# A change to a kernel

A Trainium2 kernel in raw Bass. Each change is traced through the code before it is run; then its result is given, and at the end why.

## The inputs

The reference program's inputs, by name, type and shape:

~~~text
x: float32 [128, 128, 384]
adj: bool [128, 128, 128]
L0_gnn_Wq: float32 [384, 384]
L0_gnn_bq: float32 [384]
L0_gnn_Wk: float32 [384, 384]
L0_gnn_bk: float32 [384]
L0_gnn_Wv: float32 [384, 384]
L0_gnn_bv: float32 [384]
L0_gnn_Wf: float32 [384, 384]
L0_gnn_bf: float32 [384]
L1_gnn_Wq: float32 [384, 384]
L1_gnn_bq: float32 [384]
L1_gnn_Wk: float32 [384, 384]
L1_gnn_bk: float32 [384]
L1_gnn_Wv: float32 [384, 384]
L1_gnn_bv: float32 [384]
L1_gnn_Wf: float32 [384, 384]
L1_gnn_bf: float32 [384]
~~~

## The kernel

This version passes the check below. Parts that the changes do not touch are left out, as marked.

~~~python
from contextlib import ExitStack
import numpy as np
import concourse.bass as bass
from concourse import mybir
F32 = mybir.dt.float32
F16 = mybir.dt.float16
U8 = mybir.dt.uint8
I32 = mybir.dt.int32
ALU = mybir.AluOpType
ACT = mybir.ActivationFunctionType
AX_X = mybir.AxisListType.X
P = 128
EPS = 1e-5
NEG = 9000000000000000.0
LAYERS = 2
def build(nc, x, adj, layers, out):
    GRAPHS, NODES, H = x.shape
    HEADS = 6
    DH = H // HEADS
    KT = H // P
    PER = 4
    TOK = PER * NODES
    GROUPS = GRAPHS // PER
    PAIRS = HEADS // 2
    assert NODES == P and GROUPS % 2 == 0
    HS = 4.0
    PROJ_TOP = 2.0 ** 12
    OUT_TOP = 2.0 ** 8
    LEAST = 2.0 ** -20
    FIRST, LAST = -1, LAYERS * GROUPS
    AHEAD = 4
    X_BUFFERS = 7
    V_SLOTS = 10
    CONSTS = 4
    CHUNKS = 2 * KT
    SQ = 32
    QUADS = P // SQ
    RUN = KT * SQ
    P_RUN = HEADS * SQ
    PIECES = (((0, 1), (2, 3)), ((4, 5), (6, 7, 8)), ((9, 10), (11, 12)), ((13, 14), (15, 16, 17)))
    QK_BANKS = 2
    def exists(t):
        return 0 <= t <= LAST - 1
    def unit_no(t):
        return min(t, LAST)
    def layer_of(t):
        return 0 if t < AHEAD else 1 if t >= LAST - AHEAD else (t - AHEAD + 1) % 2
    def group_of(t):
        if t < AHEAD:
            return t
        if t >= LAST - AHEAD:
            return t - LAST + GROUPS
        return (t - AHEAD) // 2 if layer_of(t) else (t + AHEAD - 1) // 2
    def first_layer_slot(group):
        return group if group < AHEAD else 2 * group - AHEAD + 1
    def chunks_done(i, part):
        return [p // KT for p in PIECES[i][part] if p % KT == KT - 1]
    def unit_count(t, each=1, plus=0):
        return each * unit_no(t) + plus
    def group_count(t, each=1, plus=0):
        return each * group_of(t) + plus
    def adj_count(t):
        return 16 * (unit_no(t) // 2 + 1)
    def x_count(group):
        return 16 * (group // X_BUFFERS + 1)
    def wait(eng, sem, value):
        if value > 0:
            eng.wait_ge(sem, value)
    def graph_at(t, i, steps):
        return t + (i + steps) // PER, (i + steps) % PER
    def pair_at(t, i):
        return [] if i % 2 else [graph_at(t, i, -5), graph_at(t, i, -4)]
    A, B = LAST - 2, LAST - 1
    HALVED = 2
    def halved(t):
        return HALVED <= t < A - 1
    def halved_count(t, i):
        return PER * (t - HALVED) + i + 1
    SPARE = [(GROUPS - AHEAD - 1 - k) % X_BUFFERS for k in range(2)]
    def over_slots(slot):
        for t in range(1, A):
            slot(t)
    with ExitStack() as ctx:
        def sb(name, shape, dt):
            return ctx.enter_context(nc.sbuf_tensor(name, shape, dt))
        def bank(name):
            return ctx.enter_context(nc.psum_tensor(name, [P, 512], F32))
        def sem(name):
            return ctx.enter_context(nc.semaphore(name))
        NAMES = ("q", "k", "v", "f")
        p_half = [sb(f"p_half{k}", [P, KT, 2 * H], F16) for k in range(2)]
        w_raw = [[sb(f"w{n}_raw{l}", [P, KT, H], F32)[:, :, :] if l or j >= 2 else p_half[j][:, :, :].bitcast(F32)
                  for j, n in enumerate(NAMES)] for l in range(LAYERS)]
        w_hi = [[sb(f"w{n}_hi{l}", [P, KT, H], F16) for n in NAMES] for l in range(LAYERS)]
        w_lo = [[sb(f"w{n}_lo{l}", [P, KT, H], F16) for n in NAMES] for l in range(LAYERS)]
# ... lines 96 to 115 left out
        both = sb("both", [P, 2], F32)
# ... lines 117 to 121 left out
        x_tile = [sb(f"x_tile{b}", [P, PER, H], F32) for b in range(X_BUFFERS)]
        adj_u8 = [sb(f"adj_u8_{b}", [P, PER, NODES], U8) for b in range(2)]
        mask = [sb(f"mask{b}", [P, PER, NODES], F32) for b in range(2)]
        stats = [sb(f"stats{k}", [P, 6], F32) for k in range(2)]
        mean_var = [sb(f"mean_var{k}", [P, 2], F32) for k in range(2)]
# ... lines 127 to 129 left out
        h = [sb(f"h{k}", [P, H], F32) for k in range(2)]
        h_blocks = [sb(f"h_blocks{k}", [P, QUADS, RUN], F32) for k in range(2)]
        h_moved = [sb(f"h_moved{k}", [P, QUADS, RUN], F32) for k in range(2)]
        p_blocks = [sb(f"p_blocks{k}", [P, QUADS, P_RUN], F32) for k in range(2)]
        p_moved = [sb(f"p_moved{k}", [P, QUADS, P_RUN], F32) for k in range(2)]
        v_bias_wide = x_tile[X_BUFFERS - 1][:, 0, :].rearrange("p (c k) -> p c k", c=KT)
        f_bias_raw = x_tile[X_BUFFERS - 1][0:1, 1, :]
        h_dram = nc.dram_tensor("h_dram", (PER, QUADS, SQ, QUADS, RUN), F32, kind="Internal").ap()
        p_dram = nc.dram_tensor("p_dram", (PER, QUADS, SQ, QUADS, P_RUN), F32, kind="Internal").ap()
# ... lines 139 to 142 left out
        v = sb("v", [P, V_SLOTS, H], F32)
        probs = [sb(f"probs{k}", [P, HEADS, NODES], F32) for k in range(2)]
        row_min = [sb(f"row_min{k}", [P, HEADS], F32) for k in range(2)]
        row_sum = [sb(f"row_sum{k}", [P, HEADS], F32) for k in range(2)]
        row_rcp = [sb(f"row_rcp{k}", [P, HEADS], F32) for k in range(2)]
        ct_hi = [sb(f"ct_hi{k}", [P, KT, NODES], F16) for k in range(2)]
        ct_lo = [sb(f"ct_lo{k}", [P, KT, NODES], F16) for k in range(2)]
        ps_scores = [bank(f"ps_scores{k}") for k in range(4)]
        ps_shared = [bank("ps_shared0"), bank("ps_shared1")]
        ps_qk = [bank(f"ps_qk{k}") for k in range(QK_BANKS)]
        CAST_ORDER = (2, 0, 1, 3)
# ... lines 154 to 160 left out
        setup_chain = sem("setup_chain")
        biases_turned = sem("biases_turned")
        largest_found = sem("largest_found")
        largest_turned = sem("largest_turned")
        peaks_set = sem("peaks_set")
        largest_shared = sem("largest_shared")
        largest_taken = sem("largest_taken")
        value_turned = sem("value_turned")
        value_peak_set = sem("value_peak_set")
        value_shared = sem("value_shared")
        w_scales_set = sem("w_scales_set")
        scales_set = sem("scales_set")
        w_hi_set = sem("w_hi_set")
        weights_scaled = sem("weights_scaled")
        weights_set = sem("weights_set")
        next_weights_set = sem("next_weights_set")
        v_bias_spread = sem("v_bias_spread")
        out_bias_summed = sem("out_bias_summed")
        out_bias_set = sem("out_bias_set")
        mask_set = sem("mask_set")
        stats_found = sem("stats_found")
        mean_found = sem("mean_found")
        var_ready = sem("var_ready")
        rstd_ready = sem("rstd_ready")
        norm_ready = sem("norm_ready")
        h_ready = sem("h_ready")
        res_ready = sem("res_ready")
        first_turned = sem("first_turned")
        first_set = sem("first_set")
        h_blocked = sem("h_blocked")
        h_kept = [sem(f"h_kept{i}") for i in range(PER)]
        h_back = [sem(f"h_back{i}") for i in range(PER)]
        ht_hi_set = sem("ht_hi_set")
        ht_set = sem("ht_set")
        v_projected = sem("v_projected")
        v_hi_set = sem("v_hi_set")
        v_set = sem("v_set")
        qk_projected = sem("qk_projected")
        qk_hi_set = sem("qk_hi_set")
        qk_set = sem("qk_set")
        scored = sem("scored")
        masked = sem("masked")
        exp_done = sem("exp_done")
        rcp_ready = sem("rcp_ready")
        probs_ready = sem("probs_ready")
        p_blocked = sem("p_blocked")
        p_kept = [sem(f"p_kept{i}") for i in range(PER)]
        p_back = [sem(f"p_back{i}") for i in range(PER)]
        p_hi_set = sem("p_hi_set")
        p_set = sem("p_set")
        ctx_summed = sem("ctx_summed")
        ct_hi_set = sem("ct_hi_set")
        ct_set = sem("ct_set")
        out_summed = sem("out_summed")
        out_added = sem("out_added")
        stored = [sem(f"stored{i}") for i in range(PER)]
        def x_of(t):
            return x_tile[group_of(t) % X_BUFFERS]
        def probs_of(t, i):
            if t == B:
                tile = x_tile[SPARE[i // 2]][:, 2 * (i % 2):2 * (i % 2) + 2, :]
                return tile.rearrange("p a (s k) -> p (a s) k", k=NODES)
            return probs[i % 2][:, :, :]
        def score_bank(i, odd):
            return ps_scores[2 * (i % 2) + odd]
        def ctx_bank(i):
            return ps_shared[i % 2]
        def out_bank(i):
            return ps_shared[i % 2]
        def v_bank(t, i):
            return ps_qk[i % 2] if t == B else ps_shared[1 - i % 2] if t == 0 else ps_shared[1] if t == 1 else ps_shared[i % 2]
        def v_of(t, i):
            return v[:, (PER * t + i) % V_SLOTS, :]
        def v_part(t, i, part):
            return v_of(t, i).bitcast(F16)[:, part * H:(part + 1) * H]
        def p_part(i, part):
            return p_half[i % 2][:, part, :]
        def small_bank(l):
            return (ps_scores[3], ps_shared[0])[l]
        def first_bank(i):
            return (ps_qk[0], ps_qk[1], ps_scores[0], ps_scores[1])[i]
        def sum_bank(l):
            return (ps_scores[2], ps_shared[0])[l]
        ps_value = small_bank(0)
        def p_back_tile(t, i):
            if t < HALVED and i >= 2:
                return p_half[i % 2][:, 0:2, :].rearrange("p a n -> p (a n)").bitcast(F32).rearrange("p (a n) -> p a n", a=QUADS)
            return p_moved[i % 2][:, :, :]
        def moved_in_order(tile):
            return tile[:, :, :].rearrange("p a (c k) -> p c a k", c=KT)
        def in_order(view):
            return view.rearrange("p c (a k) -> p c a k", a=QUADS)
        def head_of(s):
            return 2 * (s % PAIRS) + s // PAIRS
        block = ctx.enter_context(nc.Block())
        @block.sync
        def _(sp):
            def load_x(t, i):
                graph = group_count(t, PER, i)
                g = group_of(t)
                if g == X_BUFFERS - 1:
                    sp.wait_ge(out_bias_summed, LAYERS)
                if g >= X_BUFFERS:
                    wait(sp, stored[i], group_count(t, 16, 16 * (1 - X_BUFFERS)))
                sp.dma_start(x_of(t)[:, i, :], x[graph:graph + 1, :, :].rearrange("b n d -> n (b d)")
                             ).then_inc(x_loaded[g % X_BUFFERS][i], 16)
            def load_adj(t):
                first = group_count(t, PER)
                if unit_no(t) >= 2:
                    wait(sp, mask_set, unit_count(t, 1, -1))
                sp.dma_start(adj_u8[unit_no(t) % 2][:, :, :],
                             adj[first:first + PER, :, :].rearrange("b q k -> q b k")
                             ).then_inc(adj_loaded[unit_no(t) % 2], 16)
            def load_biases(l):
                for j, b in enumerate(("bq", "bk", "bv")):
                    sp.dma_start(bias_rows[l][j * KT:(j + 1) * KT, :], layers[l][b].rearrange("(c p) -> c p", p=P)
                                 ).then_inc(b_loaded[l], 16)
            def load_weight(l, j):
                sp.dma_start(w_raw[l][j][:, :, :], layers[l]["W" + NAMES[j]].rearrange("(c p) n -> p c n", p=P)
                             ).then_inc(w_loaded[l][j], 16)
            def load_out_bias(l):
                wait(sp, out_bias_summed, l)
                sp.dma_start(f_bias_raw[:, :], layers[l]["bf"].rearrange("(a n) -> a n", a=1)).then_inc(f_loaded, 16)
            def keep_blocks(t, i, blocked, blocks, dram, kept, back):
                wait(sp, back[i], unit_count(t, 16 * QUADS))
                wait(sp, blocked, unit_count(t, PER, i + 1))
                sp.dma_start(dram[i, :, :, :, :].rearrange("a r b n -> (a r) b n"), blocks[i % 2][:, :, :]
                             ).then_inc(kept[i], 16)
            def bring_back(t, i, dram, moved, kept, back):
                wait(sp, kept[i], unit_count(t, 16, 16))
                for quad in range(QUADS):
                    sp.dma_start(moved[quad * SQ:(quad + 1) * SQ, :, :],
                                 dram[i, :, :, quad, :].rearrange("a r n -> r a n")).then_inc(back[i], 16)
            def keep_probs(t, i):
                keep_blocks(t, i, p_blocked, p_blocks, p_dram, p_kept, p_back)
            def bring_probs(t, i):
                du, di = graph_at(t, i, -2)
                eu, ei = graph_at(t, i, -4)
                if halved(du):
                    sp.wait_ge(p_set, halved_count(du, di))
                elif t >= A - 1:
                    sp.wait_ge(ctx_summed, unit_count(t, PER, i - 1))
                elif exists(eu):
                    sp.wait_ge(ctx_summed, unit_count(eu, PER, ei + 1))
                elif i >= 2:
                    sp.wait_ge(weights_set, CAST_ORDER.index(1) + 1)
                bring_back(t, i, p_dram, p_back_tile(t, i), p_kept, p_back)
            def keep_h(t, i):
                keep_blocks(t - 1, i, h_blocked, h_blocks, h_dram, h_kept, h_back)
            def bring_h(t, i):
                wait(sp, ht_set, unit_count(t - 1, PER, i - 1))
                bring_back(t - 1, i, h_dram, h_moved[i % 2], h_kept, h_back)
            def store(t, i):
                graph = group_count(t, PER, i)
                sp.wait_ge(out_added, unit_count(t, PER, i + 1))
                sp.dma_start(out[graph:graph + 1, :, :].rearrange("b n d -> n (b d)"),
                             x_of(t)[:, i, :]).then_inc(stored[i], 16)
            def slot(t):
                for i in range(PER):
                    pu, pi = graph_at(t, i, -2)
                    hu, hi = graph_at(t, i, 9)
                    su, si = graph_at(t, i, -6)
                    if exists(pu):
                        keep_probs(pu, pi)
                    if exists(hu):
                        keep_h(hu, hi)
                    if exists(su) and layer_of(su) == 1:
                        store(su, si)
                    if i == 0 and exists(t + 2):
                        load_adj(t + 2)
                    if exists(t + 4) and layer_of(t + 4) == 0:
                        load_x(t + 4, i)
                    if exists(pu):
                        bring_probs(pu, pi)
                    if exists(hu):
                        bring_h(hu, hi)
# ... lines 337 to 429 left out
        def _(pool):
            def norm(t, i):
                done = unit_count(t, PER, i + 1)
                wait(pool, h_ready, unit_count(t, PER, i - 1))
                wait(pool, mean_found, done)
                nc.gpsimd.tensor_scalar(var_eps[i % 2][:, :], mean_var[i % 2][:, 1:2], EPS, HS ** -2, ALU.add,
                                        ALU.mult).then_inc(var_ready, 1)
                pool.wait_ge(var_ready, done)
                nc.gpsimd.tensor_tensor(rstd[i % 2][:, :], var_eps[i % 2][:, :], minus_half[:, :], ALU.pow).then_inc(rstd_ready, 1)
                wait(pool, rstd_ready, done)
                nc.gpsimd.tensor_scalar(shift[i % 2][:, :], mean_var[i % 2][:, 0:1], rstd[i % 2][:, :], -1.0, ALU.mult,
                                        ALU.mult).then_inc(norm_ready, 1)
            def add_out_bias(t, i):
                l = layer_of(t)
                xs = x_of(t)[:, i, :]
                pool.wait_ge(h_ready, unit_count(t, PER, i + 1))
                if unit_no(t) <= AHEAD and i == 0:
                    pool.wait_ge(out_bias_set, l + 1)
                nc.gpsimd.tensor_tensor(xs, xs, out_bias[l][:, :], ALU.add).then_inc(res_ready, 1)
            def scale_probs(t, i):
                pool.wait_ge(rcp_ready, unit_count(t, PER, i + 1))
                nc.gpsimd.tensor_tensor(probs_of(t, i), probs_of(t, i),
                                        row_rcp[i % 2][:, :].rearrange("p (a o) -> p a o", o=1)
                                        .to_broadcast([P, HEADS, NODES]), ALU.mult).then_inc(probs_ready, 1)
            def h_lo(t, i):
                b, rows = unit_no(t) % 2, slice(i * NODES, (i + 1) * NODES)
                pool.wait_ge(ht_hi_set, unit_count(t, PER, i + 1))
                nc.gpsimd.tensor_tensor(in_order(ht_lo[b][:, :, rows]), moved_in_order(h_moved[i % 2]),
                                        in_order(ht_hi[b][:, :, rows]), ALU.subtract).then_inc(ht_set, 1)
            def next_weights_lo(j):
                pool.wait_ge(w_hi_set, 4 + CAST_ORDER.index(j) + 1)
                nc.gpsimd.tensor_tensor(w_lo[1][j][:, :, :], w_raw[1][j][:, :, :], w_hi[1][j][:, :, :], ALU.subtract
                                        ).then_inc(next_weights_set, 1)
            def p_lo(t, i):
                pool.wait_ge(p_hi_set, halved_count(t, i))
                nc.gpsimd.tensor_tensor(p_part(i, 1), p_moved[i % 2][:, :, :].rearrange("p a n -> p (a n)"), p_part(i, 0),
                                        ALU.subtract).then_inc(p_set, 1)
            def slot(t):
                for i in range(PER):
                    nu, ni = graph_at(t, i, 10)
                    hu, hi = graph_at(t, i, 8)
                    pu, pi = graph_at(t, i, -1)
                    lu, li = graph_at(t, i, -3)
                    if exists(nu):
                        norm(nu, ni)
                    if exists(t + 1):
                        add_out_bias(t + 1, i)
                    if exists(pu):
                        scale_probs(pu, pi)
                    if halved(lu):
                        p_lo(lu, li)
                    if exists(hu):
                        h_lo(hu, hi)
                    if t == 1:
                        next_weights_lo(CAST_ORDER[i])
# ... lines 485 to 536 left out
        def _(pe):
            def turn_largest(l):
                pe.wait_ge(largest_found, 5 * (l + 1))
                pe.transpose(small_bank(l)[0:6, H:H + P], largest[:, :], ident[:, :]).then_inc(largest_turned, 1)
            def turn_biases(l):
                pe.wait_ge(b_loaded[l], 48)
                if l == 1:
                    pe.wait_ge(v_set, PER)
                pe.transpose(small_bank(l)[:, H:H + 3 * KT], bias_rows[l][:, :], ident[0:3 * KT, 0:3 * KT]
                             ).then_inc(biases_turned, 1)
            def turn_value_peak():
                pe.wait_ge(largest_found, 1)
                pe.transpose(ps_value[0:1, 0:P], largest[:, 2:3], ident[:, :]).then_inc(value_turned, 1)
            def share_value_peak():
                pe.wait_ge(value_peak_set, 1)
                pe.matmul(ps_value[:, P:P + 1], ones[0:1, :], value_peak[:, :], start=True, stop=True
                          ).then_inc(value_shared, 1)
            def share_largest(l):
                pe.wait_ge(peaks_set, l + 1)
                pe.matmul(small_bank(l)[:, H:H + 6], ones[0:6, :], peaks[:, :], start=True, stop=True).then_inc(largest_shared, 1)
            def sum_out_bias(l):
                pe.wait_ge(v_bias_spread, l + 1)
                pe.wait_ge(w_loaded[l][3], 16)
                pe.wait_ge(f_loaded, 16 * (l + 1))
                if l == 1:
                    pe.wait_ge(largest_taken, 2)
                acc = sum_bank(l)[:, 0:H]
                for c in range(KT):
                    pe.matmul(acc, v_bias_wide[:, c, :], w_raw[l][3][:, c, :], start=(c == 0), stop=False)
                pe.matmul(acc, ones[0:1, :], f_bias_raw[0:1, :], start=False, stop=True).then_inc(out_bias_summed, 1)
            def three(acc, a_hi, a_lo, b_hi, b_lo, first=True, last=True):
                pe.matmul(acc, a_hi, b_hi, start=first, stop=False)
                pe.matmul(acc, a_hi, b_lo, start=False, stop=False)
                return pe.matmul(acc, a_lo, b_hi, start=False, stop=last)
            def keep_busy(products):
                for _ in range(products):
                    pe.matmul(ps_shared[0][:, :], idle_work[:, 0:P], idle_work[:, :], start=True, stop=True)
            def turn_first(i):
                pe.wait_ge(h_ready, i + 1)
                for c in range(KT):
                    mm = pe.transpose(first_bank(i)[:, c * P:(c + 1) * P], h[i % 2][:, c * P:(c + 1) * P], ident[:, :])
                mm.then_inc(first_turned, 1)
            def weights_split(l, j):
                pe.wait_ge((weights_set, next_weights_set)[l], CAST_ORDER.index(j) + 1)
            def h_split(t, graphs):
                if t == 0:
                    pe.wait_ge(first_set, graphs)
                else:
                    pe.wait_ge(ht_set, unit_count(t - 1, PER, graphs))
            def project_v(t, i):
                b, l = unit_no(t) % 2, layer_of(t)
                h_split(t, i + 1)
                if unit_no(t) <= AHEAD and i == 0:
                    weights_split(l, 2)
                cu, ci = graph_at(t, i, -8)
                ou, oi = graph_at(t, i, -10)
                if t == B:
                    pe.wait_ge(qk_set, unit_count(B, CHUNKS, CHUNKS - 1 + min(i, 1)))
                    if i >= 2:
                        pe.wait_ge(v_set, unit_count(t, PER, i - 1))
                elif t == 1:
                    pe.wait_ge(v_set, unit_count(t, PER, i if i else -1))
                elif i % 2 == 0 and exists(cu):
                    pe.wait_ge(ct_set, unit_count(cu, PER, ci + 1))
                elif i % 2 and exists(ou):
                    pe.wait_ge(out_added, unit_count(ou, PER, oi + 1))
                elif t == 2:
                    pe.wait_ge(v_set, unit_count(t, PER))
                else:
                    wait(pe, v_set, unit_count(t, PER, i - 1))
                rows = slice(i * NODES, (i + 1) * NODES)
                for c in range(KT):
                    mm = three(v_bank(t, i)[:, 0:H], ht_hi[b][:, c, rows], ht_lo[b][:, c, rows], w_hi[l][2][:, c, :],
                               w_lo[l][2][:, c, :], c == 0, c == KT - 1)
                mm.then_inc(v_projected, 1)
            def project_qk(t, piece):
                b, l = unit_no(t) % 2, layer_of(t)
                chunk, c = piece // KT, piece % KT
                if piece == 0:
                    h_split(t, PER)
                if c == 0 and chunk % KT == 0 and unit_no(t) <= AHEAD:
                    weights_split(l, chunk // KT)
                if c == 0:
                    wait(pe, qk_set, unit_count(t, CHUNKS, chunk - QK_BANKS + 1))
                which, cols = chunk // KT, slice((chunk % KT) * P, (chunk % KT + 1) * P)
                mm = three(ps_qk[chunk % QK_BANKS][:, :], w_hi[l][which][:, c, cols],
                           w_lo[l][which][:, c, cols], ht_hi[b][:, c, :], ht_lo[b][:, c, :], c == 0, c == KT - 1)
                if c == KT - 1:
                    mm.then_inc(qk_projected, 1)
            def apply_probs(t, i):
                vu, vi = graph_at(t, i, 8)
                if i % 2 and vu < B:
                    pe.wait_ge(v_set, unit_count(vu, PER, vi + 1))
                else:
                    wait(pe, out_added, unit_count(t, PER, i - 1))
                    pe.wait_ge(v_set, unit_count(t, PER, i + 1))
                if (t, i) == (0, 0):
                    pe.wait_ge(largest_taken, LAYERS)
                    pe.wait_ge(out_bias_set, LAYERS)
                if halved(t):
                    pe.wait_ge(p_set, halved_count(t, i))
                    terms = [(v_part(t, i, a), p_part(i, b)) for a, b in ((0, 0), (1, 0), (0, 1))]
                else:
                    pe.wait_ge(p_back[i], unit_count(t, 16 * QUADS, 16 * QUADS))
                    terms = [(v_of(t, i), p_back_tile(t, i).rearrange("p a n -> p (a n)"))]
                for c in range(PAIRS):
                    for k, (values, turned) in enumerate(terms):
                        turned = turned.rearrange("p (a s k) -> p s a k", a=QUADS, s=HEADS)
                        for odd in range(2):
                            hd = 2 * c + odd
                            mm = pe.matmul(ctx_bank(i)[odd * DH:(odd + 1) * DH, c * P:(c + 1) * P],
                                           values[:, hd * DH:(hd + 1) * DH], turned[:, odd * PAIRS + c, :, :],
                                           start=k == 0, stop=k == len(terms) - 1)
                mm.then_inc(ctx_summed, 1)
            def score(t, i):
                b = unit_no(t) % 2
                if i == 0:
                    pe.wait_ge(qk_set, unit_count(t, CHUNKS, CHUNKS))
                if (t, i) == (0, 0):
                    pe.wait_ge(scales_set, 1)
                    pe.wait_ge(out_bias_set, 1)
                wait(pe, masked, unit_count(t, PER, i - 1))
                cols = slice(i * NODES, (i + 1) * NODES)
                for c in range(PAIRS):
                    for q, k, first, last in ((qk_hi, qk_hi, True, False), (qk_hi, qk_lo, False, False),
                                              (qk_lo, qk_hi, False, True)):
                        for odd in range(2):
                            rows = slice(odd * DH, (odd + 1) * DH)
                            mm = pe.matmul(score_bank(i, odd)[:, c * P:(c + 1) * P], q[b][rows, c, cols],
                                           k[b][rows, KT + c, cols], start=first, stop=last)
                mm.then_inc(scored, 1)
            def output(t, i):
                l = layer_of(t)
                vu, vi = graph_at(t, i, 8)
                if i % 2 == 0 and vu < B:
                    pe.wait_ge(v_set, unit_count(vu, PER, vi + 1))
                pe.wait_ge(ct_set, unit_count(t, PER, i + 1))
                if unit_no(t) <= AHEAD and i == 0:
                    weights_split(l, 3)
                for c in range(KT):
                    mm = three(out_bank(i)[:, 0:H], ct_hi[i % 2][:, c, :], ct_lo[i % 2][:, c, :], w_hi[l][3][:, c, :],
                               w_lo[l][3][:, c, :], c == 0, c == KT - 1)
                mm.then_inc(out_summed, 1)
            def slot(t):
                for i in range(PER):
                    ou, oi = graph_at(t, i, -5)
                    if exists(t) and i % 2 == 0:
                        score(t, i)
                        score(t, i + 1)
                    for pu, pi in pair_at(t, i):
                        if exists(pu):
                            apply_probs(pu, pi)
                    if exists(t + 1):
                        for piece in PIECES[i][0] + PIECES[i][1]:
                            project_qk(t + 1, piece)
                    if exists(t + 1):
                        project_v(t + 1, i)
                    if exists(ou):
                        output(ou, oi)
            def last_units():
                score(A, 0)
                apply_probs(A - 2, 3)
                project_qk(B, 0)
                score(A, 1)
                project_qk(B, 1)
                project_qk(B, 2)
                output(A - 2, 3)
                score(A, 2)
                for piece in range(3, 6):
                    project_qk(B, piece)
                apply_probs(A - 1, 0)
                apply_probs(A - 1, 1)
                score(A, 3)
                for piece in range(6, 14):
                    project_qk(B, piece)
                output(A - 1, 0)
                output(A - 1, 1)
                for piece in range(14, 16):
                    project_qk(B, piece)
                apply_probs(A - 1, 2)
                apply_probs(A - 1, 3)
                for piece in range(16, 18):
                    project_qk(B, piece)
                output(A - 1, 2)
                score(B, 0)
                score(B, 1)
                output(A - 1, 3)
                score(B, 2)
                score(B, 3)
                apply_probs(A, 0)
                apply_probs(A, 1)
                project_v(B, 0)
                output(A, 0)
                output(A, 1)
                apply_probs(A, 2)
                apply_probs(A, 3)
                project_v(B, 1)
                output(A, 2)
                output(A, 3)
                project_v(B, 2)
                apply_probs(B, 0)
# ... lines 738 to 767 left out
            project_v(1, 1)
            score(0, 0)
            score(0, 1)
            for piece in range(6):
                project_qk(1, piece)
            project_v(1, 2)
            score(0, 2)
            score(0, 3)
            turn_biases(1)
            project_qk(1, 6)
# ... lines 778 to 790 left out
        def _(act):
            def weights_hi(l, j):
                act.wait_ge(w_scales_set, 3 if l else 1 if j == 2 else 2)
                if l == 1:
                    if j == 3:
                        act.wait_ge(out_bias_summed, LAYERS)
                    nc.scalar.activation(w_raw[1][j][:, :, :], w_raw[1][j][:, :, :], ACT.Copy,
                                         scale=w_scale[1][:, j:j + 1]).then_inc(weights_scaled, 1)
                    act.wait_ge(weights_scaled, CAST_ORDER.index(j) + 1)
                    nc.scalar.activation(w_hi[1][j][:, :, :], w_raw[1][j][:, :, :], ACT.Copy).then_inc(w_hi_set, 1)
                    return
                nc.scalar.activation(w_hi[l][j][:, :, :], w_raw[l][j][:, :, :], ACT.Copy,
                                     scale=w_scale[l][:, j:j + 1]).then_inc(w_hi_set, 1)
            def relu(t, i):
                if 2 <= PER * t + i < PER + 2:
                    act.wait_ge(first_turned, PER * t + i - 1)
                elif t >= 1:
                    act.wait_ge(h_blocked, unit_count(t - 1, PER, i - 1))
                act.wait_ge(norm_ready, unit_count(t, PER, i + 1))
                xs = x_of(t)[:, i, :]
                nc.scalar.activation(h[i % 2][:, :], xs, ACT.Relu, bias=shift[i % 2][:, :],
                                     scale=rstd[i % 2][:, :]).then_inc(h_ready, 1)
            def h_hi(t, i):
                b, rows = unit_no(t) % 2, slice(i * NODES, (i + 1) * NODES)
                if i == 0:
                    wait(act, qk_projected, unit_count(t - 2, CHUNKS, CHUNKS))
                if t == 0:
                    act.wait_ge(first_turned, i + 1)
                    nc.scalar.activation(ht_hi[0][:, :, rows], first_bank(i)[:, 0:H].rearrange("p (c k) -> p c k", c=KT),
                                         ACT.Copy).then_inc(ht_hi_set, 1)
                    return
                act.wait_ge(h_back[i], unit_count(t - 1, 16 * QUADS, 16 * QUADS))
                nc.scalar.activation(in_order(ht_hi[b][:, :, rows]), moved_in_order(h_moved[i % 2]), ACT.Copy
                                     ).then_inc(ht_hi_set, 1)
            def v_out(t, i):
                wait(act, ctx_summed, unit_count(t, PER, i + 1 - V_SLOTS))
                act.wait_ge(v_projected, unit_count(t, PER, i + 1))
                if halved(t):
                    nc.scalar.activation(v_part(t, i, 0), v_bank(t, i)[:, 0:H], ACT.Copy).then_inc(v_hi_set, 1)
                    return
                if t == A - 1 and i == 0:
                    act.wait_ge(v_set, unit_count(t, PER))
                nc.scalar.activation(v_of(t, i), v_bank(t, i)[:, 0:H], ACT.Copy).then_inc(v_set, 1)
            def p_hi(t, i):
                act.wait_ge(p_back[i], unit_count(t, 16 * QUADS, 16 * QUADS))
                act.wait_ge(ctx_summed, unit_count(t, PER, i - 1))
                nc.scalar.activation(p_part(i, 0), p_moved[i % 2][:, :, :].rearrange("p a n -> p (a n)"), ACT.Copy
                                     ).then_inc(p_hi_set, 1)
            def qk_hi_out(t, chunk):
                b = unit_no(t) % 2
                if t in (0, AHEAD) and chunk == 0:
                    act.wait_ge(scales_set, layer_of(t) + 1)
                act.wait_ge(qk_projected, unit_count(t, CHUNKS, chunk + 1))
                nc.scalar.activation(qk_hi[b][:, chunk, :], ps_qk[chunk % QK_BANKS][:, :], ACT.Identity,
                                     bias=qk_bias[layer_of(t)][:, chunk // KT, chunk % KT:chunk % KT + 1]
                                     ).then_inc(qk_hi_set, 1)
            def ctx_hi(t, i):
                wait(act, out_summed, unit_count(t, PER, i - 1))
                act.wait_ge(ctx_summed, unit_count(t, PER, i + 1))
                nc.scalar.activation(ct_hi[i % 2][:, :, :], ctx_bank(i)[:, 0:H].rearrange("p (c k) -> p c k", c=KT),
                                     ACT.Copy).then_inc(ct_hi_set, 1)
            def exp(t, i):
                wait(act, rcp_ready, unit_count(t, PER, i - 1))
                act.wait_ge(masked, unit_count(t, PER, i + 1))
                tile = probs_of(t, i)
                for s in range(HEADS):
                    ins = nc.scalar.activation(tile[:, s, :], tile[:, s, :], ACT.Exp,
                                               bias=row_min[i % 2][:, s:s + 1], scale=-1.0,
                                               accum_out=row_sum[i % 2][:, s:s + 1])
                ins.then_inc(exp_done, 1)
            def make_mask(t):
                b, l = unit_no(t) % 2, layer_of(t)
                if t in (0, AHEAD):
                    act.wait_ge(scales_set, l + 1)
                act.wait_ge(adj_loaded[b], adj_count(t))
                nc.scalar.activation(mask[b][:, :, :], adj_u8[b][:, :, :], ACT.Identity,
                                     bias=mask_shift[l][:, :], scale=mask_scale[l][:, :]).then_inc(mask_set, 1)
            def slot(t):
                for i in range(PER):
                    nu, ni = graph_at(t, i, 10)
                    pu, pi = graph_at(t, i, -1)
                    hu, hi = graph_at(t, i, 8)
                    if exists(pu):
                        exp(pu, pi)
                    if t == 1:
                        weights_hi(1, CAST_ORDER[i])
                    for cu, ci in pair_at(t, i):
                        if exists(cu):
                            ctx_hi(cu, ci)
                    lu, li = graph_at(t, i, -3)
                    if halved(lu):
                        p_hi(lu, li)
                    if exists(t + 1):
                        for chunk in chunks_done(i, 0):
                            qk_hi_out(t + 1, chunk)
                    if exists(nu):
                        relu(nu, ni)
                    if exists(hu):
                        h_hi(hu, hi)
                    if exists(t + 1):
                        if i == 2:
                            make_mask(t + 1)
                        for chunk in chunks_done(i, 1):
                            qk_hi_out(t + 1, chunk)
                        v_out(t + 1, i)
# ... lines 896 to 986 left out
        def _(dve):
            chained = [0]
            def then(instruction):
                chained[0] += 1
                instruction.then_inc(setup_chain, 1)
                dve.wait_ge(setup_chain, chained[0])
            def take_biases(l):
                dve.wait_ge(biases_turned, l + 1)
                then(nc.vector.tensor_copy(bias_raw[l][:, :], small_bank(l)[:, H:H + 3 * KT]))
            def spread_v_bias(l):
                wait(dve, out_bias_summed, l)
                for c in range(KT):
                    ins = nc.vector.tensor_scalar(v_bias_wide[:, c, :], ones[:, :], v_bias_raw[l][:, c:c + 1], None,
                                                  ALU.mult)
                ins.then_inc(v_bias_spread, 1)
            def find_largest_bias(l):
                nc.vector.tensor_reduce(largest[:, 4:6], qk_bias_raw[l], AX_X, ALU.max,
                                        apply_absolute_value=True).then_inc(largest_found, 1)
            def find_largest(l, j):
                dve.wait_ge(w_loaded[l][j], 16)
                nc.vector.tensor_reduce(largest[:, j:j + 1], w_raw[l][j][:, :, :].rearrange("p c n -> p (c n)"),
                                        AX_X, ALU.max, apply_absolute_value=True).then_inc(largest_found, 1)
            def find_value_peak():
                dve.wait_ge(value_turned, 1)
                nc.vector.tensor_reduce(value_peak[:, :], ps_value[0:1, 0:P], AX_X, ALU.max).then_inc(value_peak_set, 1)
            def find_value_scale():
                dve.wait_ge(value_shared, 1)
                then(nc.vector.tensor_scalar(bound[:, 2:3], ps_value[:, P:P + 1], float(H), LEAST, ALU.mult, ALU.max))
                then(nc.vector.tensor_scalar(power[:, 2:3].bitcast(I32), bound[:, 2:3].bitcast(I32), 0x7F800000, None,
                                             ALU.bitwise_and))
                then(nc.vector.reciprocal(inverse[:, 2:3], power[:, 2:3]))
                nc.vector.tensor_scalar(w_scale[0][:, 2:3], inverse[:, 2:3], PROJ_TOP, None, ALU.mult
                                        ).then_inc(w_scales_set, 1)
            def first_lo(i):
                rows = slice(i * NODES, (i + 1) * NODES)
                dve.wait_ge(ht_hi_set, i + 1)
                nc.vector.tensor_tensor(ht_lo[0][:, :, rows], first_bank(i)[:, 0:H].rearrange("p (c k) -> p c k", c=KT),
                                        ht_hi[0][:, :, rows], ALU.subtract).then_inc(first_set, 1)
            def find_peaks(l):
                dve.wait_ge(largest_turned, l + 1)
                then(nc.vector.tensor_reduce(peak[:, :], small_bank(l)[0:6, H:H + P], AX_X, ALU.max))
                nc.vector.tensor_scalar(peaks[:, :], ident[0:6, 0:6], peak[:, :], None, ALU.mult).then_inc(peaks_set, 1)
            def take_largest(l):
                dve.wait_ge(largest_shared, l + 1)
                nc.vector.tensor_copy(largest_all[:, :], small_bank(l)[:, H:H + 6]).then_inc(largest_taken, 1)
            def find_scales(l):
                dve.wait_ge(largest_taken, l + 1)
                then(nc.vector.tensor_scalar(bound[:, 0:3], largest_all[:, 0:3], float(H), LEAST, ALU.mult, ALU.max))
                nc.vector.tensor_scalar(bound[:, 3:4], largest_all[:, 3:4], LEAST, None, ALU.max)
                then(nc.vector.tensor_tensor(bound[:, 0:2], bound[:, 0:2], largest_all[:, 4:6], ALU.add))
                then(nc.vector.tensor_scalar(power[:, :].bitcast(I32), bound[:, :].bitcast(I32), 0x7F800000, None,
                                             ALU.bitwise_and))
                then(nc.vector.reciprocal(inverse[:, :], power[:, :]))
                nc.vector.tensor_scalar(w_scale[l][:, 0:2 + l], inverse[:, 0:2 + l], PROJ_TOP, None, ALU.mult)
                nc.vector.tensor_scalar(w_scale[l][:, 3:4], inverse[:, 3:4], OUT_TOP, None, ALU.mult
                                        ).then_inc(w_scales_set, 1)
            def find_other_scales(l):
# ... lines 1044 to 1047 left out
                then(nc.vector.tensor_scalar(minus_scale[l][:, :], both[:, 0:1],
                                             -float(DH) ** -0.5 / (PROJ_TOP * HS) ** 2, None, ALU.mult))
                then(nc.vector.reciprocal(exp_inverse[:, :], minus_scale[l][:, :]))
                nc.vector.tensor_scalar(mask_scale[l][:, :], exp_inverse[:, :], -NEG, None, ALU.mult)
# ... lines 1052 to 1056 left out
            def weights_lo(j):
                dve.wait_ge(w_hi_set, CAST_ORDER.index(j) + 1)
                nc.vector.scalar_tensor_tensor(out=w_lo[0][j][:, :, :], in0=w_raw[0][j][:, :, :],
                                               scalar=w_scale[0][:, j:j + 1], in1=w_hi[0][j][:, :, :],
                                               op0=ALU.mult, op1=ALU.subtract).then_inc(weights_set, 1)
            def keep_out_bias(l):
                dve.wait_ge(out_bias_summed, l + 1)
                nc.vector.tensor_copy(out_bias[l][:, :], sum_bank(l)[:, 0:H]).then_inc(out_bias_set, 1)
            def statistics(t, i):
                done = unit_count(t, PER, i + 1)
                g = group_of(t)
                wait(dve, norm_ready, unit_count(t, PER, i - 1))
                if layer_of(t) == 0:
                    dve.wait_ge(x_loaded[g % X_BUFFERS][i], x_count(g))
                if layer_of(t) == 1:
                    dve.wait_ge(out_added, unit_count(first_layer_slot(g), PER, i + 1))
                xs = x_of(t)[:, i, :]
                nc.vector.bn_stats(stats[i % 2][:, :], xs).then_inc(stats_found, 1)
                wait(dve, stats_found, done)
                nc.vector.bn_aggr(mean_var[i % 2][:, :], stats[i % 2][:, :]).then_inc(mean_found, 1)
            def turn_blocks(out, view, cols):
                return nc.vector.transpose(out.rearrange("p b (c k) -> p b c k", c=cols),
                                           view.rearrange("p (c b r) -> p b c r", c=cols, b=QUADS))
            def h_turn(t, i):
                du, di = graph_at(t, i, -2)
                if du >= 1:
                    dve.wait_ge(h_kept[di], unit_count(du - 1, 16, 16))
                wait(dve, h_ready, unit_count(t, PER, i + 1))
                turn_blocks(h_blocks[i % 2][:, :, :], h[i % 2][:, :], KT).then_inc(h_blocked, 1)
            def probs_turn(t, i):
                du, di = graph_at(t, i, -2)
                if exists(du):
                    wait(dve, p_kept[di], unit_count(du, 16, 16))
                wait(dve, probs_ready, unit_count(t, PER, i + 1))
                turn_blocks(p_blocks[i % 2][:, :, :], probs_of(t, i).rearrange("p a k -> p (a k)"), HEADS
                            ).then_inc(p_blocked, 1)
            def invert_sums(t, i):
                wait(dve, exp_done, unit_count(t, PER, i + 1))
                wait(dve, probs_ready, unit_count(t, PER, i - 1))
                nc.vector.reciprocal(row_rcp[i % 2][:, :], row_sum[i % 2][:, :]).then_inc(rcp_ready, 1)
            def v_lo(t, i):
                dve.wait_ge(v_hi_set, halved_count(t, i))
                nc.vector.tensor_tensor(v_part(t, i, 1), v_bank(t, i)[:, 0:H], v_part(t, i, 0), ALU.subtract
                                        ).then_inc(v_set, 1)
            def ctx_lo(t, i):
                dve.wait_ge(ct_hi_set, unit_count(t, PER, i + 1))
                nc.vector.tensor_tensor(ct_lo[i % 2][:, :, :], ctx_bank(i)[:, 0:H].rearrange("p (c k) -> p c k", c=KT),
                                        ct_hi[i % 2][:, :, :], ALU.subtract).then_inc(ct_set, 1)
            def qk_lo_out(t, chunk):
                b = unit_no(t) % 2
                dve.wait_ge(qk_hi_set, unit_count(t, CHUNKS, chunk + 1))
                nc.vector.scalar_tensor_tensor(
                    out=qk_lo[b][:, chunk, :], in0=ps_qk[chunk % QK_BANKS][:, :],
                    scalar=qk_bias[layer_of(t)][:, chunk // KT, chunk % KT:chunk % KT + 1],
                    in1=qk_hi[b][:, chunk, :], op0=ALU.add, op1=ALU.subtract).then_inc(qk_set, 1)
            def mask_and_min(t, i):
                b = unit_no(t) % 2
                if i == 0:
                    wait(dve, mask_set, unit_count(t, 1, 1))
                if t < B:
                    wait(dve, p_blocked, unit_count(t, PER, i - 1))
                else:
                    for k in range(2 * (i % 2), 2 * (i % 2) + 2):
                        dve.wait_ge(stored[k], 16 * (GROUPS - AHEAD - i // 2))
                    dve.wait_ge(exp_done, unit_count(t, PER, i - 1))
                wait(dve, scored, unit_count(t, PER, i + 1))
                tile = probs_of(t, i)
                for s in range(HEADS):
                    ins = nc.vector.tensor_tensor_reduce(
                        tile[:, s, :], score_bank(i, s // PAIRS)[:, (s % PAIRS) * P:(s % PAIRS + 1) * P],
                        mask[b][:, i, :], minus_scale[layer_of(t)][:, :], 3.0e38, ALU.add, ALU.min,
                        row_min[i % 2][:, s:s + 1])
                ins.then_inc(masked, 1)
            def add_residual(t, i):
                l = layer_of(t)
                dve.wait_ge(res_ready, unit_count(t, PER, i + 1))
                dve.wait_ge(out_summed, unit_count(t, PER, i + 1))
                xs = x_of(t)[:, i, :]
                nc.vector.scalar_tensor_tensor(out=xs, in0=out_bank(i)[:, 0:H], scalar=out_scale[l][:, :], in1=xs,
                                               op0=ALU.mult, op1=ALU.add).then_inc(out_added, 1)
            def slot(t):
                for i in range(PER):
                    hu, hi = graph_at(t, i, 9)
                    ou, oi = graph_at(t, i, -6)
                    pu, pi = graph_at(t, i, -2)
                    eu, ei = graph_at(t, i, -1)
                    sums = [graph_at(t, i, k) for k in (10, 11)]
                    vu, vi = graph_at(t, i, 3)
                    if i % 2 == 0 and exists(ou):
                        add_residual(ou, oi)
                    if exists(pu):
                        probs_turn(pu, pi)
                    if i % 2 and exists(ou):
                        add_residual(ou, oi)
                    if i % 2 and halved(vu):
                        v_lo(vu, vi)
                    if exists(hu):
                        h_turn(hu, hi)
                    for k, (su, si) in enumerate(sums):
                        if exists(su) and (su in (AHEAD, B)) == (k == 0):
                            statistics(su, si)
                    if exists(eu):
                        invert_sums(eu, ei)
                    for cu, ci in pair_at(t, i):
                        if exists(cu):
                            ctx_lo(cu, ci)
                    if exists(t):
                        mask_and_min(t, i)
                    if exists(t + 1):
                        for chunk in chunks_done(i, 0) + chunks_done(i, 1):
                            qk_lo_out(t + 1, chunk)
                    if i % 2 and halved(t + 1):
                        v_lo(t + 1, i)
            def last_units():
# ... lines 1171 to 1312 left out
_WEIGHTS = ("Wq", "bq", "Wk", "bk", "Wv", "bv", "Wf", "bf")
def kernel(**inputs):
# ... lines 1315 to 1318 left out
    for name, a in inputs.items():
        a = np.ascontiguousarray(a)
        arrays[f"in_{name}"] = a
        aps[name] = nc.dram_tensor(f"in_{name}", a.shape, mybir.dt.from_np(a.dtype), kind="ExternalInput").ap()
    out = nc.dram_tensor("out_x", inputs["x"].shape, F32, kind="ExternalOutput").ap()
# ... lines 1324 to 1328 left out
~~~

## The check

Each version is built for the chip and then run in the instruction-level simulator with its race detector on. The run must end, and the outputs must be finite and agree with the reference within bounds. A version can fail by a data race, a semaphore race, a deadlock, NaN or inf, wrong values, a read of memory that it has not written, or a refusal by the build. The simulator fills memory that was never written with NaN and refuses most reads of bytes that still belong to an earlier tile.

## Change 1, to the kernel above

~~~diff
--- before.py
+++ after.py
@@ -623,6 +623,29 @@
                            w_lo[l][which][:, c, cols], ht_hi[b][:, c, :], ht_lo[b][:, c, :], c == 0, c == KT - 1)
                 if c == KT - 1:
                     mm.then_inc(qk_projected, 1)
+            def contexts_free(t, i):
+                vu, vi = graph_at(t, i, 8)
+                if i % 2 and vu < B:
+                    pe.wait_ge(v_set, unit_count(vu, PER, vi + 1))
+                else:
+                    wait(pe, out_added, unit_count(t, PER, i - 1))
+                    pe.wait_ge(v_set, unit_count(t, PER, i + 1))
+                pe.wait_ge(p_set, halved_count(t, i))
+            def half_contexts(graphs, phase):
+                for c in range(PAIRS):
+                    for k, (a, b) in enumerate(((0, 0), (1, 0), (0, 1))):
+                        for g, (t, i) in enumerate(graphs):
+                            keys = slice(((g + phase) % 2) * DH, ((g + phase) % 2 + 1) * DH)
+                            turned = p_part(i, b).rearrange("p (a s k) -> p s a k", a=QUADS, s=HEADS)
+                            for odd in range(2):
+                                hd = 2 * c + odd
+                                last = phase == 1 and c == PAIRS - 1 and k == 2
+                                mm = pe.matmul(ctx_bank(i)[odd * DH:(odd + 1) * DH, c * P:(c + 1) * P],
+                                               v_part(t, i, a)[keys, hd * DH:(hd + 1) * DH],
+                                               turned[keys, odd * PAIRS + c, :, :],
+                                               start=phase == 0 and c == 0 and k == 0, stop=last)
+                            if last:
+                                mm.then_inc(ctx_summed, 1)
             def apply_probs(t, i):
                 vu, vi = graph_at(t, i, 8)
                 if i % 2 and vu < B:
@@ -662,8 +685,11 @@
                                               (qk_lo, qk_hi, False, True)):
                         for odd in range(2):
                             rows = slice(odd * DH, (odd + 1) * DH)
-                            mm = pe.matmul(score_bank(i, odd)[:, c * P:(c + 1) * P], q[b][rows, c, cols],
-                                           k[b][rows, KT + c, cols], start=first, stop=last)
+                            for half in range(2):
+                                part = slice(half * DH, (half + 1) * DH)
+                                mm = pe.matmul(score_bank(i, odd)[part, c * P:(c + 1) * P],
+                                               q[b][rows, c, i * NODES + half * DH:i * NODES + (half + 1) * DH],
+                                               k[b][rows, KT + c, cols], start=first, stop=last)
                 mm.then_inc(scored, 1)
             def output(t, i):
                 l = layer_of(t)
@@ -680,11 +706,19 @@
             def slot(t):
                 for i in range(PER):
                     ou, oi = graph_at(t, i, -5)
-                    if exists(t) and i % 2 == 0:
+                    pair = [(pu, pi) for pu, pi in pair_at(t, i) if exists(pu)]
+                    if len(pair) == 2 and halved(pair[0][0]) and halved(pair[1][0]):
                         score(t, i)
+                        contexts_free(*pair[0])
+                        contexts_free(*pair[1])
+                        half_contexts(pair, 0)
                         score(t, i + 1)
-                    for pu, pi in pair_at(t, i):
-                        if exists(pu):
+                        half_contexts(pair, 1)
+                    else:
+                        if i % 2 == 0:
+                            score(t, i)
+                            score(t, i + 1)
+                        for pu, pi in pair:
                             apply_probs(pu, pi)
                     if exists(t + 1):
                         for piece in PIECES[i][0] + PIECES[i][1]:
~~~

### Trace

1. The diff, in order.
 - `contexts_free`: new; waits on `v_set`, `out_added`, `p_set`.
 - `half_contexts`: new; writes both `ps_shared` banks, reads `v_part` and `p_part` by 64-key halves, increments `ctx_summed`.
 - `score`: each product becomes two, on partitions 0-63 and 64-127 of its `ps_scores` bank.
 - `slot` of the tensor engine: when both graphs of a pair are halved, the order is score, waits, half 0, score, half 1; otherwise the old order.

2. Shapes. `PIECES` ends at piece 17, so CHUNKS*KT = 2*KT*KT = 18, giving KT = 3, H = 384, DH = 64, PAIRS = 3. In `score`, the stationary operand is `q[b][rows, c, i*128+half*64 : +64]`, 64 rows by 64 columns; the moving operand is 64 rows by 128. The output is 64 partitions starting at 0 or 64, 128 fp32 columns. Query token equals output partition, so half 1 lands where the old product put tokens 64-127. Row start 0 or 64 and column start 0 or 64 are legal tile starts in the Trainium skill's TensorE page.

3. Does the split of `score` harm the written bits? For c = 0, the hi-hi product with start set clears the bank on quadrants 0 and 1 for half 0, and on 2 and 3 for half 1. The two later terms add. At c = 1 start clears bits again, but c = 0 is finished and its data stays. Row tile `odd` writes only `score_bank(i, odd)`, so two row tiles never share a score bank. `masked` for graph i-2 still guards reuse. Closed.

4. Arithmetic of `half_contexts`. For i = 0 in slot t the pair is (t-2,3), (t-1,0): banks 1 and 0. For i = 2 it is (t-1,1), (t-1,2): banks 1 and 0. Phase 0: g=0 takes keys 0-63, g=1 keys 64-127; phase 1 swaps. Partitions of `v_part` and of `p_part` are both keys, so lhsT and rhs start on the same partition, and the two halves add to the full contraction. The terms (0,0), (1,0), (0,1) match `apply_probs`. The 768 columns of `p_part` split as 4*6*32, so `turned[keys, odd*PAIRS+c, :, :]` is 64 by 4 by 32, the old operand cut in rows.

5. Is start on only the first product enough? At phase 0, c = 0, k = 0, odd 0 clears quadrants 0-1 of the whole bank, and odd 1 clears 2-3. At c = 1, k = 0 carries no start: the bits of columns 128-255 are clear, so it overwrites and sets; k = 1 and 2 add. c = 2 is the same on columns 256-383. In phase 1 every bit is set, so all 9 products per odd add. This is the idiom the Trainium skill's PSUM page allows: start on the first matmul of the bank and quadrant, disjoint columns after it. Does anything clear the bits between phases? Only `score(t, i + 1)` lies between, and it writes `ps_scores`. `stop` has no effect on trn2 bits. Closed.

6. Two row tiles in one bank? During phase 0, bank 1 receives only row tile 0 and bank 0 only row tile 64. In phase 1 the assignment swaps, so bank 1 gets row tile 64 after row tile 0. Between them sit the 3*3*2*2 = 36 products of `score(t, i + 1)`, on both row tiles. The skill's TensorE page has matmuls starting and ending in program order, so the last phase 0 write is over before phase 1's first can run beside it. The odd = 0 and odd = 1 products of one graph use one row tile and different column tiles, which may share a bank.

7. Counts. `last` is true at phase 1, c = 2, k = 2; the increment sits after the odd loop, on the odd = 1 product. g=0 increments first, then g=1: order (t-2,3), (t-1,0), one each, as before. `ctx_hi` of g=0 may read bank 1 while g=1 writes bank 0: different banks.

8. Are the banks free at phase 0? At i = 0, graph (t-2,3) gives vu = t, so `v_set` >= 4t+4: bank 1's last tenant, v of (t,3), is drained. Graph (t-1,0) waits `out_added` >= 4t-5, graph (t-2,2), the last tenant of bank 0. At i = 2, (t-1,1) waits v of (t+1,1), and (t-1,2) waits `out_added` of (t-1,0). These are the waits of `apply_probs`, moved ahead of both graphs. Input bytes: `p_set` by `halved_count` covers `p_hi` and `p_lo`, as `p_lo` waits `p_hi_set`.

9. May an input be overwritten between phases? `p_hi(t-1,1)` writes `p_half[1]` after `ctx_summed` >= 4t-4, which counts (t-2,3), now raised only at phase 1's end. `v_out` also waits on `ctx_summed`. Both hold.

10. Does the hoisted wait before the second score deadlock? At i = 0: `p_set` of (t-1,0) comes from GPSIMD slot t-1, i = 3; its `p_hi` needs `ctx_summed` of (t-2,2), summed in slot t-1, i = 2. `out_added` of (t-2,2) is the first operation of VectorE slot t. `v_set` (t,3) ends VectorE slot t-1 (ScalarE when t is not halved). None needs `score(t, 1)`.

11. At i = 2: `p_set` of (t-1,2) comes from GPSIMD slot t, i = 1, behind `scale_probs` of (t,0), which needs `score(t, 0)` and nothing of the tensor engine after i = 0. Its `p_hi` needs `ctx_summed` of (t-1,0), phase 1 at i = 0, not pair[0] of this pair. `bring_probs(t-1,2)` needs `p_set` of (t-1,0). `v_set` of (t+1,1) follows `mask_and_min` of (t,1), scored already (it comes from ScalarE when t+1 is not halved). `score(t, 3)` itself waits `masked` of (t,1). No cycle.

12. Edges. t = 3, i = 0: pair (1,3), (2,0) is mixed and takes the else branch. t = 3, i = 2: (2,1), (2,2) is the first new pair. t = A-1: (A-3,3), (A-2,0) and (A-2,1), (A-2,2) are all below A-1, hence halved; vu reaches A, below B. Odd i has an empty pair and no score. The dropped `exists(t)` is always true for t in 1..A-1. `last_units` is partly left out, but the diff changes it only through `score`.

13. Forecast. The riskiest access is phase 1's add into a bank that phase 0 wrote from the other row tile; the 36 score products between them and in-order matmul completion close it, and the single start suits the written bits. No fault was found, so a pass is the expected result, with some residue for how row tiles are checked.

Verdict before the run: it passes the check (chance of passing: 77 in 100).

### Result

The version failed with a data race.

~~~text
PsumBankConflict: PSUM bank conflict (core 0): PE WRITE(ps_shared1) and the earlier PE WRITE(ps_shared1) both use PSUM bank 5, partitions 0-31, and nothing orders them: the earlier instruction is PE instruction #1164 and engine PE is only synchronized with PE instructions through #1095. PSUM collision: two Tensor Engine matmuls from different row tiles (stationary operands at SBUF partitions 0 and 64, tiling mode 64x64) write the same PSUM bank quadrant (partitions 0-63 and 0-63) without ordering. The PE array runs different row tiles of one tiling mode concurrently; on trn2 this is NRT error 1004 (PSUM_COLLISION) at 4 or more fp32 columns per matmul and silently wrong sums at 1-2 columns.
Prior Instruction I-10389 :  PE Matmult out=[dt.float32@ps_shared1_set+256:[[512, 64], [1, 128]]] in=[dt.float16@p_half1_set+832:[[2304, 64], [192, 4], [1, 32]], dt.float16@v_set+7168:[[7680, 64], [1, 64]]] start_tensor_calc=False stop_tensor_calc=False tile_size=(64, 64) tile_position=(0, 0) 
Current Instruction I-10430 :  PE Matmult out=[dt.float32@ps_shared1_set:[[512, 64], [1, 128]]] in=[dt.float16@p_half1_set+147456:[[2304, 64], [192, 4], [1, 32]], dt.float16@v_set+498432:[[7680, 64], [1, 64]]] start_tensor_calc=False stop_tensor_calc=False tile_size=(64, 64) tile_position=(64, 0) 
~~~

## Trying a fix

PE instruction #1164, the prior write, is phase 0's last odd = 0 product into `ps_shared1`: `p_half1_set+832` is part 1 at c = 2, and v offset 7168 is slot 9, graph (2,1). The current write, at offsets 147456 = 64*2304 and 498432, is phase 1's first product, on keys 64-127. PE is known to have finished only through #1095. The change's swapped `keys` slice puts row tiles 0 and 64 in one bank; the products of `score(t, i + 1)` between the phases carry no wait on phase 0. Queue order, on which step 6 relied, does not protect two row tiles. The swap hits both banks in every such pair. A repair must make phase 1 wait for completed phase 0 products; a counter raised there lets the second score stay between.

~~~diff
--- before.py
+++ after.py
@@ -210,4 +210,5 @@
         p_set = sem("p_set")
         ctx_summed = sem("ctx_summed")
+        halves_summed = sem("halves_summed")
         ct_hi_set = sem("ct_hi_set")
         ct_set = sem("ct_set")
@@ -633,4 +634,6 @@
                 pe.wait_ge(p_set, halved_count(t, i))
             def half_contexts(graphs, phase):
+                if phase == 1:
+                    pe.wait_ge(halves_summed, halved_count(*graphs[1]) - 1)
                 for c in range(PAIRS):
                     for k, (a, b) in enumerate(((0, 0), (1, 0), (0, 1))):
@@ -645,6 +648,6 @@
                                                turned[keys, odd * PAIRS + c, :, :],
                                                start=phase == 0 and c == 0 and k == 0, stop=last)
-                            if last:
-                                mm.then_inc(ctx_summed, 1)
+                            if c == PAIRS - 1 and k == 2:
+                                mm.then_inc(ctx_summed if phase else halves_summed, 1)
             def apply_probs(t, i):
                 vu, vi = graph_at(t, i, 8)
~~~

Each graph raises `halves_summed` once, at its last phase 0 product. The first new pair, (2,1) and (2,2), reaches 2, and `halved_count(2, 2) - 1` is 2; each later pair adds 2 to both. Phase 1 thus starts after both banks' phase 0 writes, and the awaited increments stand earlier in the same queue. Remaining risks are one more semaphore and the simulator's handling of the single start and late stop, which the race may have hidden. A pass is likely. Chance of passing: 85 in 100.

The patched version passed the check.

The run confirms that phase 0 and phase 1 are ordered, and that the single start and late stop give right values; the patched version was not run on a chip. The wait cures the fault and keeps `score(t, i + 1)` between the phases. It gives up any overlap of phase 1 with phase 0's tail, and phase 1's first write to one bank also waits for phase 0 in the other.

## Why change 1 failed

The deciding rule is in the message and in the Trainium skill's PSUM page: different row tiles may not write one bank quadrant at the same time, and software must order them. Before the change, each product of `apply_probs` contracted all 128 keys, so a bank never took its sum from two row tiles.

An actual overlap gives error 1004 at 128 columns. Whether it would occur on a chip with 39 products between the two writes was not run.

The trace in hindsight. Step 6 went wrong. It saw the exact place, then closed it with "so the last phase 0 write is over before phase 1's first can run beside it". The cited fact says only that matmuls start and end in program order. A later one may therefore start before an earlier one ends, and the page that step 6 cites has matmuls on different row groups run concurrently, starting about 4 ns apart. The 36 products were taken as a fence. Step 13 named this access as the riskiest and repeated the same closure. The check to make there was whether any wait or explicit drain ahead of `half_contexts(pair, 1)` covers the completion of phase 0's products. The single start of step 5 and the counts of step 7 hold on recount.

To carry over. When a change lets different row tiles of one tiling mode write the same quadrant of one PSUM bank, whether or not they add, look for a wait or an explicit drain between their writes that covers the completion of the earlier ones. In-order start and end of matmuls, or products issued in between, do not replace it.
